# A change to a kernel

A Trainium2 kernel in raw Bass. Each change is traced through the code before it is run; then its result is given, and at the end why.

## The inputs

The reference program's inputs, by name, type and shape:

~~~text
x: float32 [3125, 256]
src: int32 [50000]
dst: int32 [50000]
edge_weight: float32 [50000]
L0_gnn_W: float32 [4, 256, 64]
L0_gnn_a_src: float32 [4, 64, 1]
L0_gnn_a_dst: float32 [4, 64, 1]
L0_mix_W_qkv: float32 [256, 384]
L0_mix_W_out: float32 [128, 256]
L0_mix_b_out: float32 [256]
L0_ffn_attention_mask: float32 [8, 1, 1, 128]
L0_ffn_wr: float32 [256, 1]
L0_ffn_br: float32 [1]
L0_ffn_w1: float32 [256, 1024]
L0_ffn_b1: float32 [1024]
L0_ffn_w2: float32 [1024, 256]
L0_ffn_b2: float32 [256]
~~~

## The kernel

This version passes the check below. Parts that the changes do not touch are left out, as marked.

~~~python
from contextlib import ExitStack
import numpy as np
import concourse.bass as bass
from concourse import mybir
P = 128
F32 = mybir.dt.float32
BF16 = mybir.dt.bfloat16
I32 = mybir.dt.int32
U16 = mybir.dt.uint16
ALU = mybir.AluOpType
ACT = mybir.ActivationFunctionType
AX = mybir.AxisListType
HEADS, OUT_F = 4, 64
MIX_HEADS, DIM_HEAD = 4, 32
NEG_SLOPE, LN_EPS, DEN_EPS = 0.2, 1e-5, 1e-10
LOWEST = -3.0e38
TILES = 4
RING = 4
LISTS = 8
BODY = 5
def gps_layer(nc, x_in, src_in, dst_in, ew_in, gw_in, gas_in, gad_in, wqkv_in, wout_in, bout_in,
              wr_in, br_in, w1_in, b1_in, w2_in, b2_in, out):
    N, D = x_in.shape
    E = src_in.shape[0]
    NB = -(-N // P)
    REST = N - (NB - 1) * P
    HF = HEADS * OUT_F
    ROW = HF + HEADS
    QK = MIX_HEADS * DIM_HEAD
    ADV = HEADS + QK
    HW = ROW + ADV
    FF = w1_in.shape[1]
    FC = FF // P
    KC = D // P
    GE = TILES * P
    NG = -(-E // GE)
    EREST = E - (NG - 1) * GE
    PAD = GE - EREST
    PREST = EREST // TILES
    LOOPS = NG // LISTS
    KSEL = max(1, int(0.5 * N))
    KK = KSEL - 1 if KSEL > 1 else 1
    assert EREST % TILES == 0 and D == HF == 256 and NB % BODY == 0 and QK == P
    htab = nc.dram_tensor("htab", (NB * P, ROW), F32, kind="Internal").ap()
    dstu_d = nc.dram_tensor("dstu_d", (NG, GE), U16, kind="Internal").ap()
    dstm_d = nc.dram_tensor("dstm_d", (NG * GE,), I32, kind="Internal").ap()
    meta_d = nc.dram_tensor("meta_d", (NG, 3), I32, kind="Internal").ap()
    low_d = nc.dram_tensor("low_d", (NG, 1), I32, kind="Internal").ap()
    w_d = nc.dram_tensor("w_d", (NB, P), F32, kind="Internal").ap()
    with ExitStack() as ctx:
        def sb(name, shape, dt=F32):
            return ctx.enter_context(nc.sbuf_tensor(name, shape, dt))
        def sem(name):
            return ctx.enter_context(nc.semaphore(name))
        ps = ctx.enter_context(nc.psum_tensor("ps", [P, 8, 512], F32))
        x = sb("x", [P, NB, D])
        acc = sb("acc", [P, NB, ROW])
        kq = sb("kq", [P, 2, NB * P])
# ... lines 59 to 79 left out
        iota = sb("iota", [P, P])
# ... lines 81 to 103 left out
        G = sb("G", [P, RING, TILES, ROW])
# ... lines 105 to 108 left out
        msg = sb("msg", [P, 2, TILES, ROW])
        oh = sb("oh", [P, 2, TILES, P])
        ohT = sb("ohT", [P, 2, GE], BF16)
        et = sb("et", [P, 2, 17])
# ... lines 113 to 116 left out
        negR = sb("negR", [P, 2])
# ... lines 118 to 126 left out
        ctxT = sb("ctxT", [P, P])
        C2 = sb("C2", [P, D])
        rden = sb("rden", [P, 2, NB, HEADS])
        wtok = sb("wtok", [P, NB])
        wprod = sb("wprod", [P, D])
# ... lines 132 to 138 left out
        rank = sb("rank", [P, NB])
        wrow = kq[:, 0, :]
        junk = kq[:, 1, :]
        wtT = sb("wtT", [NB, P])
        S = {}
        for name in ("constants_ready y_weighted gelu_table masks_ready k_padding_zero wqkv_loaded "
                     "block_iota_ready kmax_of_batch sp_go gp_go dve_go act_go deviation_ready b_out_loaded "
                     "w_loaded late_weights_loaded a_loaded w_times_a w_a_ready stats_ready mean_var_ready "
                     "rstd_ready xn_ready xn_turned xnT_ready h_projected rows_staged attn_dst_v_taken "
                     "kq_projected kq_taken b_out_added dst_loaded table_steps tables_stored ranges_loaded "
                     "last_dst_loaded padding_loaded attn_dst_split kmax_steps k_exp ksum_steps ek_turned "
                     "ek_taken context_summed context_taken c2_multiplied c2_taken mix_multiplied mix_added "
                     "edge_max logit_sum logit_leaky logit_weighted max_turned running_max max_spread "
                     "max_copied exp_ready messages_ready columns_last columns_block attn_dst_last "
                     "attn_dst_block onehot_last onehot_block summed_last summed_block added_last added_block "
                     "added_first sums_split factor_last factor_block factor_first max_kept_first "
                     "max_kept_last max_kept_block final_factors denominator_steps x1_steps weight_ready "
                     "weights_turned weights_taken weights_stored weights_spread counted rank_steps xn2_added "
                     "xn2_ready xn2_turned xn2T_ready hidden_ready gelu_ready y_ready y_taken out_staged "
                     "split_steps acc_zeroed").split():
            S[name] = sem("s_" + name)
        s_x = [sem(f"ld_x{i}") for i in range(NB // BODY)]
        s_tab = [sem(f"s_tab{i}") for i in range(BODY)]
        s_list = [sem(f"s_list{i}") for i in range(LISTS)]
        s_g = [sem(f"gathered{i}") for i in range(RING)]
        s_out = [sem(f"s_out{i}") for i in range(4)]
        FIRST_BATCHES = ((0, 1), (1, BODY - 1))
        TURN_BANKS, MIX_BANKS = (3, 4, 6), (3, 4, 6, 7)
        WT_AT = 6
        DLP = 12
        block = ctx.enter_context(nc.Block())
        def groups(step, peeled=True):
            def run(eng):
                for q in range(LISTS if peeled else 0):
                    step(q, q)
                with eng.Fori(1, LOOPS - 1):
                    for q in range(LISTS):
                        step(None, q)
                for g in range((LOOPS - 1) * LISTS, NG):
                    step(g, g % LISTS)
            return run
        numbers = iter(range(1000))
        def registers(eng, *values):
            made = []
            for v in values:
                made.append(eng.alloc_register(name=f"r{next(numbers)}"))
                eng.reg_mov(made[-1], v)
            return made
        def load_ranges(eng, regs, cursor, slot):
            eng.load([r for k in range(2) for r in regs[slot + k]], meta[0:1, bass.ds(eng.snap(cursor, min_val=0, max_val=NG // 2 - 1) * 6, 6)])
            eng.reg_add(cursor, cursor, 1)
        def blocks_of(eng, regs, slot):
            return tuple(eng.snap(r, min_val=0, max_val=NB - 1) for r in regs[slot])
        @block.sync
        def _(sp):
            with nc.allow_non_contiguous_dma(reason="weights, edge columns"):
                full = (NG - 1) * GE
                def load_tokens(i):
                    lo = i * BODY
                    if i < NB // BODY - 1:
                        sp.dma_start(x[:, lo:lo + BODY, :], x_in[lo * P:(lo + BODY) * P, :].rearrange("(b p) c -> p b c", p=P)).then_inc(s_x[i], 16)
                    else:
                        sp.dma_start(x[:, lo:NB - 1, :], x_in[lo * P:(NB - 1) * P, :].rearrange("(b p) c -> p b c", p=P)).then_inc(s_x[i], 16)
                        sp.wait_ge(S["constants_ready"], 1)
                        sp.dma_start(x[0:REST, NB - 1, :], x_in[(NB - 1) * P:N, :]).then_inc(s_x[i], 16)
                load_tokens(0)
                for kc in range(KC):
                    sp.dma_start(wbig[:, kc, 0:HF].rearrange("k (h o) -> k h o", h=HEADS),
                                 gw_in[:, kc * P:(kc + 1) * P, :].rearrange("h k o -> k h o")).then_inc(S["w_loaded"], 16)
                for which, array in enumerate((gas_in, gad_in)):
                    sp.dma_start(avec[:, which, :], array.rearrange("(a h) o b -> a (h o b)", a=1).to_broadcast([P, HF])).then_inc(S["a_loaded"], 16)
                for kc in range(KC):
                    sp.dma_start(wbig[:, kc, HW - QK:HW], wqkv_in[kc * P:(kc + 1) * P, 2 * QK:3 * QK]).then_inc(S["wqkv_loaded"], 16)
                    sp.dma_start(wqk[:, kc, :], wqkv_in[kc * P:(kc + 1) * P, 0:2 * QK]).then_inc(S["wqkv_loaded"], 16)
                load_tokens(1)
                sp.dma_start(boutb[:, :], bout_in.rearrange("(a d) -> a d", a=1).to_broadcast([P, D])).then_inc(S["b_out_loaded"], 16)
                sp.dma_start(dl[0:NG - 1, :], dst_in[0:full].rearrange("(g j) -> g j", j=GE)).then_inc(S["dst_loaded"], 16)
                sp.dma_start(dl[NG - 1:NG, 0:EREST], dst_in[full:E].rearrange("(g j) -> g j", g=1)).then_inc(S["dst_loaded"], 16)
# ... lines 217 to 227 left out
                sp.dma_start(meta[:, :], meta_d.rearrange("(a g) c -> a (g c)", a=1)).then_inc(S["ranges_loaded"], 16)
                sp.dma_start(low[:, :], low_d.rearrange("(a g) c -> a (g c)", a=1).to_broadcast([P, NG])).then_inc(S["ranges_loaded"], 16)
                sp.wait_ge(S["tables_stored"], 80)
                sp.dma_start(dlast[0:PREST, :], dst_in[full:E].rearrange("(p k) -> p k", k=TILES)).then_inc(S["last_dst_loaded"], 16)
                def store_rows(t):
                    sp.wait_ge(S["rows_staged"], t + 1)
                    sp.dma_start(htab[t * P:(t + 1) * P, :], hst[:, t % BODY, :]).then_inc(s_tab[t % BODY], 16)
                m, row = registers(sp, 4, 0)
                def step(g, q):
                    if g is None or g >= LISTS:
                        sp.wait_ge(S["onehot_last"], m)
                        sp.sem_inc(S["sp_go"], 1)
                        sp.reg_add(m, m, 1)
                    r = sp.snap(row, min_val=0, max_val=NG - 2) if g is None else g
                    last = g == NG - 1
                    sp.dma_start(dstb[:, q, :], dstu_d[bass.ds(r, 1), :].to_broadcast([P, GE])).then_inc(s_list[q], 16)
                    sp.dma_start(dmr[:, q, :], dstm_d[bass.ds(r * GE, GE)].rearrange("(p k) -> p k", k=TILES)).then_inc(s_list[q], 16)
                    for tile, array in ((srcr, src_in), (wtr, ew_in), (dcr, dst_in)):
                        if last:
                            sp.dma_start(tile[0:PREST, q, :], array[full:E].rearrange("(p k) -> p k", k=TILES)).then_inc(s_list[q], 16)
                            sp.dma_start(tile[PREST:P, q, :], array[E - PAD:E].rearrange("(p k) -> p k", k=TILES)).then_inc(S["padding_loaded"], 16)
                        else:
                            sp.dma_start(tile[:, q, :], array[bass.ds(r * GE, GE)].rearrange("(p k) -> p k", k=TILES)).then_inc(s_list[q], 16)
                    sp.reg_add(row, row, 1)
                loads = [(wout[:, :], wout_in),
                         (b2b[:, :], b2_in.rearrange("(a d) -> a d", a=1).to_broadcast([P, D])),
                         (wrb[:, :], wr_in.rearrange("d (a b) -> a (d b)", a=1).to_broadcast([P, D])),
                         (brb[:, :], br_in.rearrange("(a b) -> a b", a=1).to_broadcast([P, 1])),
                         (b1r[:, :], b1_in.rearrange("(c k) -> c k", k=P))]
                loads += [(w1[:, c, :], w1_in[c * P:(c + 1) * P, :]) for c in range(KC)]
# ... lines 258 to 267 left out
                sp.wait_ge(S["weights_stored"], 16)
                sp.dma_start(wrow, w_d.rearrange("(a b) p -> a (b p)", a=1).to_broadcast([P, NB * P])).then_inc(S["weights_spread"], 16)
                for t in range(NB):
                    rows = P if t < NB - 1 else REST
# ... lines 272 to 276 left out
        def _(gp):
            gp.memset(x[:, NB - 1, :], 0.0).then_inc(S["constants_ready"], 1)
            gp.memset(dlast[:, :], -1).then_inc(S["constants_ready"], 1)
            gp.memset(neg1[:, :], -1).then_inc(S["constants_ready"], 1)
            gp.iota(iota[:, :], [[1, P]], base=0, channel_multiplier=0, allow_small_or_imprecise_dtypes=True).then_inc(S["constants_ready"], 1)
            gp.iota(part[:, :], [[0, 1]], base=0, channel_multiplier=1, allow_small_or_imprecise_dtypes=True).then_inc(S["constants_ready"], 1)
            gp.iota(nodeid[:, :], [[P, NB]], base=0, channel_multiplier=1, allow_small_or_imprecise_dtypes=True).then_inc(S["constants_ready"], 1)
            gp.iota(blkbase[:, :], [[P, NB]], base=0, channel_multiplier=0, allow_small_or_imprecise_dtypes=True).then_inc(S["constants_ready"], 1)
            gp.memset(eps[:, :], LN_EPS).then_inc(S["constants_ready"], 1)
            gp.memset(ones[:, :], 1.0).then_inc(S["constants_ready"], 1)
            gp.memset(zrow[:, :], 0.0).then_inc(S["constants_ready"], 1)
            gp.memset(et[:, :, :], LOWEST).then_inc(S["constants_ready"], 1)
            gp.memset(Rlast[:, :], LOWEST).then_inc(S["constants_ready"], 1)
            gp.memset(fsc[:, :], 0.0).then_inc(S["constants_ready"], 1)
            gp.memset(ctxT[:, :], 0.0).then_inc(S["constants_ready"], 1)
            gp.memset(acc[:, :, :], 0.0).then_inc(S["acc_zeroed"], 1)
            for name, c in dict(attn_dst_last=1, logit_sum=1, logit_leaky=1, logit_weighted=1, edge_max=1, max_turned=2, running_max=2,
                                exp_ready=3, max_spread=3, max_copied=3, messages_ready=3, onehot_last=3, summed_last=4, factor_last=4,
                                max_kept_last=4, added_last=5, columns_block=1, attn_dst_block=1, onehot_block=1, summed_block=1,
                                added_block=1, factor_block=1, max_kept_block=1, added_first=1, factor_first=1, max_kept_first=1,
                                sums_split=2).items():
                gp.sem_inc(S[name], c)
            gp.wait_ge(S["b_out_loaded"], 16)
            for t in range(NB):
                if t == NB - BODY:
                    gp.wait_ge(S["tables_stored"], 80)
                    gp.tensor_tensor(iotab, iota[:, :].unsqueeze(1).to_broadcast([P, NB, P]), blkbase[:, :].unsqueeze(2).to_broadcast([P, NB, P]), ALU.add).then_inc(S["block_iota_ready"], 1)
                gp.wait_ge(S["xn_ready"], t + 1)
                gp.tensor_tensor(x[:, t, :], x[:, t, :], boutb[:, :], ALU.add).then_inc(S["b_out_added"], 1)
            for j in range(BODY):
                gp.wait_ge(s_tab[j], 16 * (NB // BODY))
            n, lists = registers(gp, 4, 0)
            def step(g, q):
                if q == 0:
                    gp.reg_add(lists, lists, 16 * 5)
                if g == NG - 1:
                    gp.wait_ge(S["padding_loaded"], 48)
                gp.wait_ge(s_list[q], lists)
                gp.sem_inc(S["gp_go"], 1)
                if g is None or g >= RING:
                    gp.wait_ge(S["messages_ready"], n)
                    gp.sem_inc(S["gp_go"], 1)
                    gp.reg_add(n, n, 1)
                for k in range(TILES):
                    gp.indirect_dma_start(G[:, q % RING, k, :], None, htab, bass.IndirectOffsetOnAxis(ap=srcr[:, q, k:k + 1], axis=0)).then_inc(s_g[q % RING], 16)
            groups(step)(gp)
            for t in range(NB):
                gp.wait_ge(S["xn2_ready"], t + 1)
                gp.tensor_tensor(x[:, t, :], x[:, t, :], acc[:, t, 0:D], ALU.add).then_inc(S["xn2_added"], 1)
            for t in range(NB):
                gp.wait_ge(S["y_taken"], t + 1)
# ... lines 328 to 332 left out
                gp.wait_ge(S["y_weighted"], t + 1)
                gp.tensor_tensor(ob[:, t % 4, :], ob[:, t % 4, :], x[:, t, :], ALU.add).then_inc(S["out_staged"], 1)
        @block.tensor
        def _(pe):
# ... lines 337 to 373 left out
            def add_dst(p, b, columns):
                for k in range(TILES):
                    for j in range(3):
                        m = pe.matmul(ps[:, p, 4 * k:4 * k + 4], ohT[:, columns, k:GE:TILES], ad3[:, bass.ds(b, 1), j, :].rearrange("p a h -> p (a h)"),
                                      start=False, stop=False, skip_group_check=True)
                return m
            def expand(q, ready):
                first, _, last = blocks_of(pe, regs, q)
                p = q % 2
                pe.matmul(ps[:, p, 0:16], zrow[:, 0:P], zrow[:, 0:16], start=True, stop=False, skip_group_check=True)
                with pe.If(first < last):
                    with pe.Fori(first, last) as b:
                        pe.reg_add(expanded, expanded, 1)
                        pe.wait_ge(S["columns_block"], expanded)
                        add_dst(p, b, 1).then_inc(S["attn_dst_block"], 1)
                pe.wait_ge(S["columns_last"], ready)
                add_dst(p, last, 0).then_inc(S["attn_dst_last"], 1)
            def turn(q, ready):
                pe.wait_ge(S["edge_max"], ready)
                pe.transpose(ps[0:1, 2, 0:P], rm[:, q % 2:q % 2 + 1], ident[:, :]).then_inc(S["max_turned"], 1)
            def spread(q, ready):
                pe.wait_ge(S["running_max"], ready)
                if ready is n:
                    pe.wait_ge(S["exp_ready"], n)
                pe.matmul(ps[:, 5, 0:1], ones[:, :], rg[:, q % 2:q % 2 + 1], start=True, stop=True).then_inc(S["max_spread"], 1)
            def add_messages(p, tiles=range(TILES)):
                for k in tiles:
                    m = pe.matmul(ps[:, 3 + p, 0:ROW], oh[:, p, k, :], msg[:, p, k, :], start=(k == 0), stop=(k == TILES - 1))
                return m
            def sums(q, between):
                _, start, last = blocks_of(pe, regs, q)
                p = q % 2
                pe.wait_ge(S["messages_ready"], n)
                pe.wait_ge(S["added_last"], n)
                with pe.If(start < last):
                    with pe.Fori(start, last) as b:
                        pe.wait_ge(S["added_block"], visited)
                        pe.reg_add(visited, visited, 1)
                        pe.wait_ge(S["onehot_block"], visited)
                        add_messages(p).then_inc(S["summed_block"], 1)
                pe.wait_ge(S["added_block"], visited)
                pe.wait_ge(S["onehot_last"], n)
                add_messages(p, [0])
                between()
                add_messages(p, range(1, TILES)).then_inc(S["summed_last"], 1)
            load_ranges(pe, regs, cursor, 0)
            load_ranges(pe, regs, cursor, 2)
            expand(0, 1)
            for t in range(NB + 2):
# ... lines 423 to 426 left out
                if t < NB:
# ... lines 428 to 430 left out
                    if t >= 3:
                        pe.wait_ge(S["ek_taken"], t - 2)
                    pe.transpose(ps[:, TURN_BANKS[t % 3], 0:P], kq[:, 0, t * P:(t + 1) * P], ident[:, :]).then_inc(S["ek_turned"], 1)
                if t >= 2:
                    u = t - 2
                    pe.wait_ge(S["ek_taken"], u + 1)
                    pe.matmul(ps[:, 7, 0:P], adv[:, u, HEADS:ADV], ekt[:, u % BODY, :], start=(u == 0), stop=(u == NB - 1)).then_inc(S["context_summed"], 1)
            spread(0, 3)
            turn(1, 3)
            expand(2, 3)
            pe.wait_ge(S["context_taken"], MIX_HEADS)
            pe.wait_ge(S["late_weights_loaded"], 16 * 9)
            pe.matmul(ps[:, 6, 0:D], ctxT[:, :], wout[:, :], start=True, stop=True).then_inc(S["c2_multiplied"], 1)
            pe.wait_ge(S["c2_taken"], 1)
            for t in range(NB):
                if t >= 4:
                    pe.wait_ge(S["mix_added"], t - 3)
                pe.matmul(ps[:, MIX_BANKS[t % 4], 0:D], kq[:, 1, t * P:(t + 1) * P], C2[:, :], start=True, stop=True).then_inc(S["mix_multiplied"], 1)
            pe.wait_ge(S["mix_added"], NB)
            def step(g, q):
                sums(q, lambda: spread(q + 1, n) if g is None or g + 1 < NG else None)
                if q % 2 == 1 and (g is None or g + 3 < NG):
                    load_ranges(pe, regs, cursor, (q + 3) % LISTS)
                if g is None or g + 2 < NG:
                    turn(q + 2, n)
                if g is None or g + 3 < NG:
                    expand((q + 3) % LISTS, n)
                pe.reg_add(n, n, 1)
            groups(step)(pe)
            def turn_tokens(t):
                pe.wait_ge(S["xn2_ready"], t + 1)
                if t >= 2:
                    pe.wait_ge(S["xn2T_ready"], t - 1)
                for kc in range(KC):
                    m = pe.transpose(ps[:, t % 2, kc * P:(kc + 1) * P], acc[:, t, kc * P:(kc + 1) * P], ident[:, :])
                m.then_inc(S["xn2_turned"], 1)
            def up(t):
                pe.wait_ge(S["xn2T_ready"], t + 1)
                for half in range(2):
                    if t >= 1:
                        pe.wait_ge(S["gelu_ready"], 2 * t - 1 + half)
                    for c in range(half * FC // 2, (half + 1) * FC // 2):
                        for kc in range(KC):
                            m = pe.matmul(ps[:, 2 + half, (c % 4) * P:(c % 4 + 1) * P], w1[:, kc, c * P:(c + 1) * P], xnT[:, t % BODY, kc, :],
                                          start=(kc == 0), stop=(kc == KC - 1))
                    m.then_inc(S["hidden_ready"], 1)
            def down(t):
                pe.wait_ge(S["gelu_ready"], 2 * t + 1)
                if t == 2:
                    pe.wait_ge(S["c2_taken"], 2)
                if t >= 3:
                    pe.wait_ge(S["y_taken"], t - 2)
                for c in range(FC):
                    if c == FC // 2:
                        pe.wait_ge(S["gelu_ready"], 2 * t + 2)
                    m = pe.matmul(ps[:, 4 + t % 3, 0:D], hT[:, t % 2, c, :], w2[:, c, :], start=(c == 0), stop=(c == FC - 1))
                m.then_inc(S["y_ready"], 1)
# ... lines 488 to 500 left out
        def _(act):
            act.wait_ge(S["constants_ready"], 15)
            def deviation(base, n, mvs):
                act.wait_ge(S["mean_var_ready"], mvs)
                act.activation(sd[:, base:base + n], mv[:, base:base + n, 1:2].rearrange("p a b -> p (a b)"), ACT.Sqrt, bias=eps[:, 0:1]).then_inc(S["deviation_ready"], 1)
            def evacuate_kq(t):
                act.wait_ge(S["kq_projected"], t + 1)
                act.activation(kq[:, :, t * P:(t + 1) * P], ps[:, 4 + t % 2, 0:2 * P].rearrange("p (c n) -> p c n", c=2), ACT.Copy).then_inc(S["kq_taken"], 1)
            deviation(0, BODY, BODY)
            for t in range(NB):
# ... lines 511 to 521 left out
            def exponentiate(i):
                lo, hi = i * BODY * P, min((i + 1) * BODY * P, N)
                act.activation(kq[:, 0, lo:hi], kq[:, 0, lo:hi], ACT.Exp, bias=kmax[:, 1:2], accum_out=ksums[:, i:i + 1]).then_inc(S["k_exp"], 1)
            act.wait_ge(S["kmax_steps"], 2)
            exponentiate(0)
            exponentiate(1)
            for t in range(NB):
# ... lines 529 to 531 left out
                if t >= BODY:
                    act.wait_ge(S["context_summed"], t - BODY + 1)
                act.activation(ekt[:, t % BODY, :], ps[:, TURN_BANKS[t % 3], 0:P], ACT.Copy).then_inc(S["ek_taken"], 1)
            act.wait_ge(S["ranges_loaded"], 32)
            n, n3, n5, copies, cursor, blocks, joined = registers(act, 4, 3, 5, 5, 0, 1, 1)
            regs = [registers(act, 0, 0, 0) for _ in range(LISTS)]
            def rescale(f, p, b, done, count, fdone):
                act.sem_inc(S["act_go"], 1)
                act.activation(f[:, p:p + 1], Rlast[:, bass.ds(b, 1)], ACT.Exp, bias=negR[:, p:p + 1]).then_inc(S[done], 1)
                act.wait_ge(S[done], count)
                act.sem_inc(S["act_go"], 1)
                act.activation(Rlast[:, bass.ds(b, 1)], Rsb[:, p:p + 1], ACT.Copy).then_inc(S[fdone], 1)
            def split_sums(q):
                first, start, _ = blocks_of(act, regs, q)
                with act.If(first < start):
                    act.wait_ge(S["summed_last"], n)
                    act.sem_inc(S["act_go"], 1)
                    before = act.snap(n, min_val=5, max_val=NG + 4) - 5
                    for half in range(2):
                        act.activation(parts[:, half, :], ps[:, 3 + q % 2, 0:ROW], ACT.Copy, scale=mask[:, half, bass.ds(before, 1)]).then_inc(S["sums_split"], 1)
            def step(g, q):
                p = q % 2
                if q % 2 == 0:
                    load_ranges(act, regs, cursor, q)
                first, start, last = blocks_of(act, regs, q)
                act.wait_ge(S["max_spread"], n)
                act.activation(negR[:, p:p + 1], ps[:, 5, 0:1], ACT.Copy, scale=-1.0).then_inc(S["max_copied"], 1)
                act.activation(Rsb[:, p:p + 1], ps[:, 5, 0:1], ACT.Copy).then_inc(S["max_copied"], 1)
                act.wait_ge(S["summed_last"], n3)
                act.wait_ge(S["max_copied"], copies)
                act.activation(msg[:, p, :, HF:ROW], et[:, p, 0:16].rearrange("p (k h) -> p k h", k=TILES), ACT.Exp, bias=negR[:, p:p + 1]).then_inc(S["exp_ready"], 1)
                act.wait_ge(S["added_last"], n)
                act.wait_ge(S["max_kept_last"], n)
                act.wait_ge(S["max_kept_first"], joined)
                act.sem_inc(S["act_go"], 1)
                if g != 0:
                    split_sums((q - 1) % LISTS)
                with act.If(start < last):
                    with act.Fori(start, last) as b:
                        act.wait_ge(S["added_block"], blocks)
                        act.wait_ge(S["max_kept_block"], blocks)
                        act.reg_add(blocks, blocks, 1)
                        rescale(fsc, p, b, "factor_block", blocks, "max_kept_block")
                with act.If(first < start):
                    act.reg_add(joined, joined, 1)
                    rescale(fscM, p, first, "factor_first", joined, "max_kept_first")
                act.wait_ge(S["added_block"], blocks)
                act.wait_ge(S["max_kept_block"], blocks)
                act.wait_ge(S["max_kept_first"], joined)
                rescale(fsc, p, last, "factor_last", n5, "max_kept_last")
                for r, by in ((n, 1), (n3, 1), (n5, 1), (copies, 2)):
                    act.reg_add(r, r, by)
            act.wait_ge(S["masks_ready"], 2)
            groups(step)(act)
            act.wait_ge(S["added_last"], n)
            split_sums((NG - 1) % LISTS)
            act.wait_ge(S["max_kept_last"], n)
            act.wait_ge(S["max_kept_block"], blocks)
            act.wait_ge(S["max_kept_first"], joined)
            act.activation(Fin[:, :], Rlast[:, :], ACT.Exp, bias=negR[:, (NG - 1) % 2:(NG - 1) % 2 + 1]).then_inc(S["final_factors"], 1)
            act.wait_ge(S["c2_multiplied"], 2)
            act.activation(b1[:, :], ps[:, 6, 0:FC], ACT.Copy).then_inc(S["c2_taken"], 1)
            def take_tokens(t):
                act.wait_ge(S["xn2_turned"], t + 1)
                if t >= BODY:
                    act.wait_ge(S["hidden_ready"], 2 * (t - BODY + 1))
                act.activation(xnT[:, t % BODY, :, :], ps[:, t % 2, 0:D].rearrange("p (c n) -> p c n", c=KC), ACT.Copy).then_inc(S["xn2T_ready"], 1)
            for base, n in FIRST_BATCHES:
                deviation(base, n, NB + base + n)
                if base == 0:
                    take_tokens(0)
            act.activation(negR[:, 0:1], eps[:, 0:1], ACT.Gelu_apprx_tanh).then_inc(S["gelu_table"], 1)
            for t in range(NB):
                if t + 1 < NB:
# ... lines 606 to 608 left out
                for half in range(2):
                    act.wait_ge(S["hidden_ready"], 2 * t + 1 + half)
                    for c in range(half * FC // 2, (half + 1) * FC // 2):
                        m = act.activation(hT[:, t % 2, c, :], ps[:, 2 + half, (c % 4) * P:(c % 4 + 1) * P], ACT.Gelu_apprx_tanh, bias=b1[:, c:c + 1])
                    m.then_inc(S["gelu_ready"], 1)
                if t == BODY - 2:
# ... lines 615 to 619 left out
        def _(dve):
            dve.wait_ge(S["constants_ready"], 14)
            dve.tensor_scalar(ident[:, :], iota[:, :], part[:, 0:1], None, ALU.is_equal).then_inc(S["constants_ready"], 1)
            dve.tensor_scalar(tri[:, :], iota[:, :], part[:, 0:1], None, ALU.is_lt)
            def statistics(base, n, st0):
                for j in range(n):
                    dve.bn_stats(stats[:, j, :], x[:, base + j, :]).then_inc(S["stats_ready"], 1)
                dve.wait_ge(S["stats_ready"], st0 + n)
                for j in range(n):
                    dve.bn_aggr(mv[:, base + j, :], stats[:, j, :]).then_inc(S["mean_var_ready"], 1)
            def invert(base, n, k):
                dve.wait_ge(S["deviation_ready"], k)
                dve.reciprocal(rstd[:, base:base + n], sd[:, base:base + n]).then_inc(S["rstd_ready"], 1)
                dve.wait_ge(S["rstd_ready"], k)
            def normed(t):
                return dve.tensor_scalar(xn[:, t % BODY, :], x[:, t, :], mv[:, t, 0:1], rstd[:, t:t + 1], ALU.subtract, ALU.mult)
            def evacuate_h(t):
                dve.wait_ge(S["h_projected"], t + 1)
                if t >= BODY:
                    dve.wait_ge(s_tab[t % BODY], 16 * (t // BODY))
                dve.tensor_copy(hst[:, t % BODY, :], ps[:, 2 + t % 2, 0:ROW]).then_inc(S["rows_staged"], 1)
                dve.tensor_copy(adv[:, t, :], ps[:, 2 + t % 2, ROW:HW]).then_inc(S["attn_dst_v_taken"], 1)
            dve.wait_ge(s_x[0], 16)
            statistics(0, BODY, 0)
            dve.wait_ge(S["a_loaded"], 32)
            dve.wait_ge(S["w_loaded"], 32)
            for s in range(2):
                dve.tensor_tensor(aprod[:, s, :, :], wbig[:, :, 0:HF], avec[:, s:s + 1, :].to_broadcast([P, KC, HF]), ALU.mult).then_inc(S["w_times_a"], 1)
            dve.wait_ge(S["w_times_a"], 2)
            for s in range(2):
# ... lines 650 to 654 left out
            def one_block_statistics(t):
                if t % BODY == 0:
                    dve.wait_ge(s_x[t // BODY], 16 if t < NB - BODY else 32)
                    dve.wait_ge(S["mean_var_ready"], t)
                dve.bn_stats(stats[:, t % BODY, :], x[:, t, :]).then_inc(S["stats_ready"], 1)
                if t % BODY == BODY - 1:
                    dve.wait_ge(S["stats_ready"], t + 1)
                    for j in range(BODY):
                        dve.bn_aggr(mv[:, t + 1 - BODY + j, :], stats[:, j, :]).then_inc(S["mean_var_ready"], 1)
# ... lines 664 to 666 left out
            for t in range(NB):
# ... lines 668 to 702 left out
                if j == BODY - 1:
                    dve.wait_ge(S["kq_taken"], t + 1)
                    dve.tensor_reduce(kmaxs[:, i:i + 1], kq[:, 0, i * BODY * P:min((t + 1) * P, N)], AX.X, ALU.max).then_inc(S["kmax_of_batch"], 1)
            dve.wait_ge(S["kmax_of_batch"], NB // BODY)
            dve.tensor_reduce(kmax[:, 0:1], kmaxs[:, :], AX.X, ALU.max).then_inc(S["kmax_steps"], 1)
            dve.wait_ge(S["kmax_steps"], 1)
            dve.tensor_scalar(kmax[:, 1:2], kmax[:, 0:1], -1.0, None, ALU.mult).then_inc(S["kmax_steps"], 1)
            dve.memset(kq[:, 0, N:NB * P], 0.0).then_inc(S["k_padding_zero"], 1)
            dve.wait_ge(S["attn_dst_v_taken"], NB)
            dve.tensor_copy(ad3[:, :, 0, :], adv[:, :, 0:HEADS]).then_inc(S["split_steps"], 1)
            dve.wait_ge(S["split_steps"], 1)
            dve.tensor_tensor(adr[:, :, 0, :], adv[:, :, 0:HEADS], ad3[:, :, 0, :], ALU.subtract).then_inc(S["split_steps"], 1)
            dve.wait_ge(S["split_steps"], 2)
            dve.tensor_copy(ad3[:, :, 1, :], adr[:, :, 0, :]).then_inc(S["split_steps"], 1)
            dve.wait_ge(S["split_steps"], 3)
            dve.tensor_tensor(adr[:, :, 1, :], adr[:, :, 0, :], ad3[:, :, 1, :], ALU.subtract).then_inc(S["split_steps"], 1)
            dve.wait_ge(S["split_steps"], 4)
            dve.tensor_copy(ad3[:, :, 2, :], adr[:, :, 1, :]).then_inc(S["attn_dst_split"], 1)
            dve.wait_ge(S["ranges_loaded"], 32)
            dve.wait_ge(S["acc_zeroed"], 1)
            dve.tensor_scalar(mask[:, 0, :], low[:, :], part[:, 0:1], None, ALU.is_le).then_inc(S["masks_ready"], 1)
            dve.tensor_scalar(mask[:, 1, :], low[:, :], part[:, 0:1], None, ALU.is_gt).then_inc(S["masks_ready"], 1)
# ... lines 725 to 727 left out
                def of_last():
                    dve.tensor_scalar(ohT[:, 0, :], dstb[:, q, :], nodeid[:, bass.ds(last, 1)], None, ALU.is_equal).then_inc(S["columns_last"], 1)
# ... lines 730 to 746 left out
            def look_up(q):
                if q % 2 == 0:
                    load_ranges(dve, regs, cursor, q)
                if q == 0:
                    dve.reg_add(lists, lists, 16 * 5)
            def logits(q, ready, g=None):
                p = q % 2
                e = et[:, p, 0:16]
                e16 = e.rearrange("p (k h) -> p k h", k=TILES)
                def add():
                    if q % RING == 0:
                        dve.reg_add(rows, rows, 16 * TILES)
                    dve.wait_ge(s_g[q % RING], rows)
                    if g == NG - 1:
                        dve.wait_ge(S["padding_loaded"], 48)
                    dve.wait_ge(S["attn_dst_last"], ready)
                    dve.tensor_tensor(e16, ps[:, p, 0:16].rearrange("p (k h) -> p k h", k=TILES), G[:, q % RING, :, HF:ROW], ALU.add).then_inc(S["logit_sum"], 1)
                def leak():
                    dve.wait_ge(S["logit_sum"], ready)
                    dve.scalar_tensor_tensor(out=e, in0=e, scalar=NEG_SLOPE, in1=e, op0=ALU.mult, op1=ALU.max).then_inc(S["logit_leaky"], 1)
                def weight():
                    dve.wait_ge(S["logit_leaky"], ready)
                    dve.tensor_tensor(e16, e16, wtr[:, q, :].unsqueeze(2).to_broadcast([P, TILES, HEADS]), ALU.mult).then_inc(S["logit_weighted"], 1)
                def reduce():
                    dve.wait_ge(S["logit_weighted"], ready)
                    dve.tensor_reduce(rm[:, p:p + 1], e, AX.X, ALU.max).then_inc(S["edge_max"], 1)
                return add, leak, weight, reduce
            def group_max(q, ready):
                dve.wait_ge(S["max_turned"], ready)
                before = LOWEST if ready == 3 else rg[:, (q + 1) % 2:(q + 1) % 2 + 1]
                dve.tensor_scalar(rj[:, :], ps[0:1, 2, 0:P], before, LOWEST, ALU.max, ALU.max, accum_out=rg[:, q % 2:q % 2 + 1]).then_inc(S["running_max"], 1)
            def messages(q):
                p = q % 2
                dve.wait_ge(S["exp_ready"], n)
                ex = msg[:, p, :, HF:ROW].unsqueeze(3).to_broadcast([P, TILES, HEADS, OUT_F])
                dve.tensor_tensor(msg[:, p, :, 0:HF].rearrange("p k (h o) -> p k h o", h=HEADS),
                                  G[:, q % RING, :, 0:HF].rearrange("p k (h o) -> p k h o", h=HEADS), ex, ALU.mult).then_inc(S["messages_ready"], 1)
            def add_block(b, factor, sums, done):
                a = acc[:, bass.ds(b, 1), :].rearrange("p a c -> p (a c)")
                dve.scalar_tensor_tensor(out=a, in0=a, scalar=factor, in1=sums, op0=ALU.mult, op1=ALU.add).then_inc(S[done], 1)
            def one_hot(g, q, b, done):
                d = dlast[:, :] if g == NG - 1 else dcr[:, q, :]
                dve.tensor_tensor(oh[:, q % 2, :, :], iotab[:, bass.ds(b, 1), :].to_broadcast([P, TILES, P]), d.unsqueeze(2).to_broadcast([P, TILES, P]), ALU.is_equal).then_inc(S[done], 1)
            def add_last(q, between=lambda: None):
                first, start, last = blocks_of(dve, regs, q)
                p = q % 2
                total = ps[:, 3 + p, 0:ROW]
                dve.wait_ge(S["summed_last"], n)
                dve.wait_ge(S["factor_last"], n)
                dve.wait_ge(S["added_last"], n)
                dve.wait_ge(S["added_block"], visited)
                dve.sem_inc(S["dve_go"], 1)
                with dve.If(first < start):
                    dve.reg_add(joined, joined, 1)
                    dve.reg_add(parts_made, parts_made, 2)
                    dve.wait_ge(S["factor_first"], joined)
                    dve.wait_ge(S["sums_split"], parts_made)
                    dve.sem_inc(S["dve_go"], 1)
                    add_block(first, fscM[:, p:p + 1], parts[:, 0, :], "added_first")
                    between()
                    dve.wait_ge(S["added_first"], joined)
                    dve.sem_inc(S["dve_go"], 1)
                    add_block(last, fsc[:, p:p + 1], parts[:, 1, :], "added_last")
                with dve.Else():
                    add_block(last, fsc[:, p:p + 1], total, "added_last")
                    between()
            def visit(g, q, between):
                _, start, last = blocks_of(dve, regs, q)
                with dve.If(start < last):
# ... lines 816 to 821 left out
                    with dve.Fori(start, last) as b:
                        one_hot(g, q, b, "onehot_block")
                        dve.wait_ge(S["added_block"], visited)
                        dve.reg_add(visited, visited, 1)
                        dve.wait_ge(S["summed_block"], visited)
                        dve.wait_ge(S["factor_block"], visited)
                        dve.sem_inc(S["dve_go"], 1)
                        add_block(b, fsc[:, q % 2:q % 2 + 1], ps[:, 3 + q % 2, 0:ROW], "added_block")
                    one_hot(g, q, last, "onehot_last")
                    if g is None or g + 1 < NG:
                        group_max(q + 1, n)
                    between()
                with dve.Else():
                    dve.tensor_tensor(oh[:, q % 2, :, :], iota[:, :].unsqueeze(1).to_broadcast([P, TILES, P]),
                                      dmr[:, q, :].unsqueeze(2).to_broadcast([P, TILES, P]), ALU.is_equal).then_inc(S["onehot_last"], 1)
                    if g is None or g + 1 < NG:
                        group_max(q + 1, n)
                    if g != 0:
                        add_last((q - 1) % LISTS, between)
                    else:
                        between()
            look_up(0)
            look_up(2)
            columns(0, 1)
            columns(1, 2)
            for operation in logits(0, 2):
                operation()
            group_max(0, 3)
            for operation in logits(1, 3):
                operation()
            columns(2, 3)
            dve.wait_ge(S["k_exp"], NB // BODY)
            dve.tensor_reduce(ksum[:, 0:1], ksums[:, :], AX.X, ALU.add).then_inc(S["ksum_steps"], 1)
            dve.wait_ge(S["ksum_steps"], 1)
            dve.reciprocal(ksum[:, 1:2], ksum[:, 0:1]).then_inc(S["ksum_steps"], 1)
            dve.wait_ge(S["context_summed"], NB)
            for h in range(MIX_HEADS):
                s = slice(h * DIM_HEAD, (h + 1) * DIM_HEAD)
                dve.tensor_copy(ctxT[s, s], ps[s, 7, s]).then_inc(S["context_taken"], 1)
            dve.wait_ge(S["c2_multiplied"], 1)
            dve.wait_ge(S["ksum_steps"], 2)
            dve.tensor_scalar(C2[:, :], ps[:, 6, 0:D], ksum[:, 1:2], float(DIM_HEAD) ** -0.5, ALU.mult, ALU.mult).then_inc(S["c2_taken"], 1)
            dve.wait_ge(S["b_out_added"], NB)
            for t in range(NB):
                dve.wait_ge(S["mix_multiplied"], t + 1)
                dve.tensor_tensor(x[:, t, :], ps[:, MIX_BANKS[t % 4], 0:D], x[:, t, :], ALU.add).then_inc(S["mix_added"], 1)
            def step(g, q):
                add, leak, weight, reduce = [lambda: None] * 4
                if g is None or g + 2 < NG:
                    add, leak, weight, reduce = logits((q + 2) % LISTS, n, g if g is None else g + 2)
                messages(q)
                if g is None or g + 3 < NG:
                    look_up((q + 3) % LISTS)
                visit(g, q, add)
                leak()
                if g is None or g + 3 < NG:
                    columns((q + 3) % LISTS, n, weight, reduce)
                else:
                    weight()
                    reduce()
                dve.reg_add(n, n, 1)
            dve.wait_ge(S["block_iota_ready"], 1)
            dve.wait_ge(S["last_dst_loaded"], 16)
            groups(step)(dve)
            add_last((NG - 1) % LISTS)
            dve.reg_add(n, n, 1)
            dve.wait_ge(S["added_last"], n)
            dve.wait_ge(S["added_block"], visited)
            dve.wait_ge(S["final_factors"], 1)
            fb = Fin[:, :].unsqueeze(2).to_broadcast([P, NB, HEADS])
            dve.tensor_tensor(rden[:, 0, :, :], acc[:, 0:NB, HF:ROW], fb, ALU.mult).then_inc(S["denominator_steps"], 1)
            dve.wait_ge(S["denominator_steps"], 1)
            dve.tensor_scalar(rden[:, 1, :, :], rden[:, 0, :, :], DEN_EPS, None, ALU.add).then_inc(S["denominator_steps"], 1)
            dve.wait_ge(S["denominator_steps"], 2)
            dve.reciprocal(rden[:, 0, :, :], rden[:, 1, :, :]).then_inc(S["denominator_steps"], 1)
# ... lines 897 to 899 left out
            def add_graph(base, n):
                for j in range(n):
                    t = base + j
                    r = rden[:, 1, t, :].unsqueeze(2).to_broadcast([P, HEADS, OUT_F])
                    dve.tensor_tensor(gsc[:, j, :].rearrange("p (h o) -> p h o", h=HEADS), acc[:, t, 0:HF].rearrange("p (h o) -> p h o", h=HEADS), r, ALU.mult).then_inc(S["x1_steps"], 1)
                dve.wait_ge(S["x1_steps"], 2 * base + n)
                for j in range(n):
                    t = base + j
                    dve.tensor_tensor(x[:, t, :], x[:, t, :], gsc[:, j, :], ALU.add).then_inc(S["x1_steps"], 1)
                dve.wait_ge(S["x1_steps"], 2 * (base + n))
                statistics(base, n, NB + base)
            def norm_tokens(t):
                dve.tensor_scalar(acc[:, t, 0:D], x[:, t, :], mv[:, t, 0:1], rstd[:, t:t + 1], ALU.subtract, ALU.mult).then_inc(S["xn2_ready"], 1)
            def weigh_tokens(t):
                dve.wait_ge(S["xn2_ready"], t + 1)
                if t:
                    dve.wait_ge(S["weight_ready"], t)
                dve.tensor_tensor_reduce(wprod[:, :], acc[:, t, 0:D], wrb[:, :], 1.0, brb[:, 0:1], ALU.mult, ALU.add, wtok[:, t:t + 1]).then_inc(S["weight_ready"], 1)
            def take_output(t):
                dve.wait_ge(S["y_ready"], t + 1)
                dve.wait_ge(S["xn2_added"], t + 1)
                dve.wait_ge(S["weight_ready"], t + 1)
                dve.tensor_tensor(acc[:, t, 0:D], ps[:, 4 + t % 3, 0:D], b2b[:, :], ALU.add).then_inc(S["y_taken"], 1)
            for k, (base, n) in enumerate(FIRST_BATCHES):
                add_graph(base, n)
# ... lines 925 to 938 left out
            def rank_tokens(t):
                wt = wtok[:, t:t + 1]
                lo, hi = t * P, min((t + 1) * P, N)
                if t:
                    dve.wait_ge(S["counted"], 3 * t)
                    dve.tensor_scalar(junk[:, 0:lo], wrow[:, 0:lo], wt, 0.0, ALU.is_ge, ALU.add, accum_out=cnt[:, t, 0:1]).then_inc(S["counted"], 1)
                else:
                    dve.memset(cnt[:, t, 0:1], 0.0).then_inc(S["counted"], 1)
                dve.tensor_scalar(junk[:, lo:N], wrow[:, lo:N], wt, 0.0, ALU.is_gt, ALU.add, accum_out=cnt[:, t, 1:2]).then_inc(S["counted"], 1)
                dve.scalar_tensor_tensor(out=wprod[:, 0:hi - lo], in0=wrow[:, lo:hi], scalar=wt, in1=tri[:, 0:hi - lo], op0=ALU.is_equal, op1=ALU.mult, accum_out=cnt[:, t, 2:3]).then_inc(S["counted"], 1)
                dve.wait_ge(S["counted"], 3 * t + 3)
                dve.tensor_reduce(rank[:, t:t + 1], cnt[:, t, :], AX.X, ALU.add).then_inc(S["rank_steps"], 1)
                dve.wait_ge(S["rank_steps"], 2 * t + 1)
                dve.scalar_tensor_tensor(out=mw[:, t:t + 1], in0=rank[:, t:t + 1], scalar=float(KK), in1=wt, op0=ALU.is_lt, op1=ALU.mult).then_inc(S["rank_steps"], 1)
# ... lines 953 to 962 left out
_INS = ["x", "src", "dst", "edge_weight", "L0_gnn_W", "L0_gnn_a_src", "L0_gnn_a_dst", "L0_mix_W_qkv", "L0_mix_W_out",
        "L0_mix_b_out", "L0_ffn_wr", "L0_ffn_br", "L0_ffn_w1", "L0_ffn_b1", "L0_ffn_w2", "L0_ffn_b2"]
def kernel(**inputs):
# ... lines 966 to 969 left out
    for name in _INS:
        a = np.ascontiguousarray(inputs[name])
        arrays[f"in_{name}"] = a
        args.append(nc.dram_tensor(f"in_{name}", a.shape, mybir.dt.from_np(a.dtype), kind="ExternalInput").ap())
    out = nc.dram_tensor("out_0", inputs["x"].shape, F32, kind="ExternalOutput").ap()
# ... lines 975 to 978 left out
~~~

## The check

Each version is built for the chip and then run in the instruction-level simulator with its race detector on. The run must end, and the outputs must be finite and agree with the reference within bounds. A version can fail by a data race, a semaphore race, a deadlock, NaN or inf, wrong values, a read of memory that it has not written, or a refusal by the build. The simulator fills memory that was never written with NaN and refuses most reads of bytes that still belong to an earlier tile. The race detector takes semaphore waits and drains, with what follows from them, as order. Queue order serves between TensorE's matmuls and transposes, except in the row-tile case below; on another engine it does not order a compute instruction's write after an earlier compute instruction's read, whatever the distance. It also counts as data races, when nothing orders them, two engines on one PSUM bank and 32-partition quadrant, reads included; two matmuls from different row tiles of one tiling mode into one bank and quadrant; and two Pool instructions in which different Q7 cores both read or both write the same 16 partitions, the cores being counted from each operand's start partition. A wait on an engine's compute instruction covers its earlier compute instructions. Most reads of SBUF or PSUM bytes last written under another tensor's name are refused, padding included.

## Change 1, to the kernel above

~~~diff
--- before.py
+++ after.py
@@ -155,15 +155,17 @@
                      "max_kept_last max_kept_block final_factors denominator_steps x1_steps weight_ready "
                      "weights_turned weights_taken weights_stored weights_spread counted rank_steps xn2_added "
                      "xn2_ready xn2_turned xn2T_ready hidden_ready gelu_ready y_ready y_taken out_staged "
-                     "split_steps acc_zeroed").split():
+                     "split_steps acc_zeroed iota_taken").split():
             S[name] = sem("s_" + name)
         s_x = [sem(f"ld_x{i}") for i in range(NB // BODY)]
         s_tab = [sem(f"s_tab{i}") for i in range(BODY)]
         s_list = [sem(f"s_list{i}") for i in range(LISTS)]
         s_g = [sem(f"gathered{i}") for i in range(RING)]
         s_out = [sem(f"s_out{i}") for i in range(4)]
+        exq = ps[:, 7, 256:256 + 8 * TILES].rearrange("p (s k h) -> p s k h", s=2, k=TILES)
+        iotap = ps[:, 7, 384:512]
         FIRST_BATCHES = ((0, 1), (1, BODY - 1))
-        TURN_BANKS, MIX_BANKS = (3, 4, 6), (3, 4, 6, 7)
+        TURN_BANKS, MIX_BANKS = (3, 4, 6), (3, 4, 6)
         WT_AT = 6
         DLP = 12
         block = ctx.enter_context(nc.Block())
@@ -443,9 +445,9 @@
             pe.matmul(ps[:, 6, 0:D], ctxT[:, :], wout[:, :], start=True, stop=True).then_inc(S["c2_multiplied"], 1)
             pe.wait_ge(S["c2_taken"], 1)
             for t in range(NB):
-                if t >= 4:
-                    pe.wait_ge(S["mix_added"], t - 3)
-                pe.matmul(ps[:, MIX_BANKS[t % 4], 0:D], kq[:, 1, t * P:(t + 1) * P], C2[:, :], start=True, stop=True).then_inc(S["mix_multiplied"], 1)
+                if t >= 3:
+                    pe.wait_ge(S["mix_added"], t - 2)
+                pe.matmul(ps[:, MIX_BANKS[t % 3], 0:D], kq[:, 1, t * P:(t + 1) * P], C2[:, :], start=True, stop=True).then_inc(S["mix_multiplied"], 1)
             pe.wait_ge(S["mix_added"], NB)
             def step(g, q):
                 sums(q, lambda: spread(q + 1, n) if g is None or g + 1 < NG else None)
@@ -559,7 +561,9 @@
                 act.activation(Rsb[:, p:p + 1], ps[:, 5, 0:1], ACT.Copy).then_inc(S["max_copied"], 1)
                 act.wait_ge(S["summed_last"], n3)
                 act.wait_ge(S["max_copied"], copies)
-                act.activation(msg[:, p, :, HF:ROW], et[:, p, 0:16].rearrange("p (k h) -> p k h", k=TILES), ACT.Exp, bias=negR[:, p:p + 1]).then_inc(S["exp_ready"], 1)
+                e = et[:, p, 0:16].rearrange("p (k h) -> p k h", k=TILES)
+                act.activation(msg[:, p, :, HF:ROW], e, ACT.Exp, bias=negR[:, p:p + 1])
+                act.activation(exq[:, p, :, :], e, ACT.Exp, bias=negR[:, p:p + 1]).then_inc(S["exp_ready"], 1)
                 act.wait_ge(S["added_last"], n)
                 act.wait_ge(S["max_kept_last"], n)
                 act.wait_ge(S["max_kept_first"], joined)
@@ -582,6 +586,7 @@
                 for r, by in ((n, 1), (n3, 1), (n5, 1), (copies, 2)):
                     act.reg_add(r, r, by)
             act.wait_ge(S["masks_ready"], 2)
+            act.wait_ge(S["iota_taken"], 1)
             groups(step)(act)
             act.wait_ge(S["added_last"], n)
             split_sums((NG - 1) % LISTS)
@@ -778,7 +783,7 @@
             def messages(q):
                 p = q % 2
                 dve.wait_ge(S["exp_ready"], n)
-                ex = msg[:, p, :, HF:ROW].unsqueeze(3).to_broadcast([P, TILES, HEADS, OUT_F])
+                ex = exq[:, p, :, :].unsqueeze(3).to_broadcast([P, TILES, HEADS, OUT_F])
                 dve.tensor_tensor(msg[:, p, :, 0:HF].rearrange("p k (h o) -> p k h o", h=HEADS),
                                   G[:, q % RING, :, 0:HF].rearrange("p k (h o) -> p k h o", h=HEADS), ex, ALU.mult).then_inc(S["messages_ready"], 1)
             def add_block(b, factor, sums, done):
@@ -832,7 +837,7 @@
                         group_max(q + 1, n)
                     between()
                 with dve.Else():
-                    dve.tensor_tensor(oh[:, q % 2, :, :], iota[:, :].unsqueeze(1).to_broadcast([P, TILES, P]),
+                    dve.tensor_tensor(oh[:, q % 2, :, :], iotap.unsqueeze(1).to_broadcast([P, TILES, P]),
                                       dmr[:, q, :].unsqueeze(2).to_broadcast([P, TILES, P]), ALU.is_equal).then_inc(S["onehot_last"], 1)
                     if g is None or g + 1 < NG:
                         group_max(q + 1, n)
@@ -858,13 +863,14 @@
             for h in range(MIX_HEADS):
                 s = slice(h * DIM_HEAD, (h + 1) * DIM_HEAD)
                 dve.tensor_copy(ctxT[s, s], ps[s, 7, s]).then_inc(S["context_taken"], 1)
+            dve.tensor_copy(iotap, iota[:, :]).then_inc(S["iota_taken"], 1)
             dve.wait_ge(S["c2_multiplied"], 1)
             dve.wait_ge(S["ksum_steps"], 2)
             dve.tensor_scalar(C2[:, :], ps[:, 6, 0:D], ksum[:, 1:2], float(DIM_HEAD) ** -0.5, ALU.mult, ALU.mult).then_inc(S["c2_taken"], 1)
             dve.wait_ge(S["b_out_added"], NB)
             for t in range(NB):
                 dve.wait_ge(S["mix_multiplied"], t + 1)
-                dve.tensor_tensor(x[:, t, :], ps[:, MIX_BANKS[t % 4], 0:D], x[:, t, :], ALU.add).then_inc(S["mix_added"], 1)
+                dve.tensor_tensor(x[:, t, :], ps[:, MIX_BANKS[t % 3], 0:D], x[:, t, :], ALU.add).then_inc(S["mix_added"], 1)
             def step(g, q):
                 add, leak, weight, reduce = [lambda: None] * 4
                 if g is None or g + 2 < NG:
@@ -881,6 +887,7 @@
                     reduce()
                 dve.reg_add(n, n, 1)
             dve.wait_ge(S["block_iota_ready"], 1)
+            dve.wait_ge(S["iota_taken"], 1)
             dve.wait_ge(S["last_dst_loaded"], 16)
             groups(step)(dve)
             add_last((NG - 1) % LISTS)
~~~

### Trace

1. The diff, hunk by hunk.
 - Semaphores and views: adds `iota_taken`; `exq` is bank 7, columns 256 to 287; `iotap` is bank 7, columns 384 to 511; `MIX_BANKS` drops bank 7.
 - Tensor mix loop: three banks, wait `mix_added >= t - 2` from t = 3.
 - Scalar `step`: two exponentials, one into `msg[..., HF:ROW]`, one into `exq`; only the second increments `exp_ready`.
 - Scalar prologue: waits `iota_taken >= 1`.
 - Vector `messages`: `ex` comes from `exq`.
 - Vector `visit`, Else branch: the one-hot reads `iotap`.
 - Vector prologue: copies `iota` to `iotap`; mix additions use `t % 3`; waits `iota_taken`.

2. Views and shapes. `8 * TILES` is 32 = 2 × 4 × 4, so `s=2, k=4, h=4` fits, and `exq[:, p, :, :]` is [128, 4, 4] like `e`. Both ranges lie inside the 512 columns of bank 7 and are disjoint from columns 0 to 127, where the context product lives. One more semaphore on 124 stays below the 256 on the core, of which some are reserved.

3. Operand legality. `exq` and `iotap` are written as fp32 by ScalarE and VectorE, which the Trainium skill's PSUM page allows for 4-byte dtypes. That page also says a VectorE instruction may take at most one tensor from PSUM. In `messages` the other input is `G`, in SBUF; in the one-hot it is `dmr`, in SBUF; the copy reads `iota` from SBUF. The broadcast in `messages` has strides 4, 1, 0 in place of ROW, 1, 0, so the dimension count is unchanged. Legal.

4. Mix loop. t = 0, 1, 2 use banks 3, 4, 6 with no wait on `mix_added`. Banks 3, 4 and 6 last held turned keys read by ScalarE; the token loop waited `ek_taken, u + 1` up to u = NB - 1. Bank 6 then held the C2 product, closed by `pe.wait_ge(S["c2_taken"], 1)`. At t = 3 bank 3 returns and the wait is `mix_added >= 1`, token 0 added. At t = 4 it is 2, token 1 added, bank 4. At t = NB - 1 the wait is NB - 3, which covers token NB - 4, the previous owner. The reader indexes `MIX_BANKS[t % 3]` too, so both sides agree.

5. First write of `iotap`. Does TensorE still touch bank 7 then? `dve.wait_ge(S["context_summed"], NB)` stands before the `ctxT` copies, and the last context matmul is the one with u = NB - 1. Afterwards the printed TensorE writes go to banks 5, 2, 0/1, 6, the mix banks 3, 4, 6 and, in the loop, 3 and 4. The `ctxT` reads and this copy share VectorE and use disjoint columns. `iota` itself was awaited through `constants_ready`. Nothing overlaps.

6. First ScalarE write of bank 7. `act.wait_ge(S["iota_taken"], 1)` precedes `groups(step)(act)`. A wait on the copy covers the earlier `ctxT` reads. VectorE reaches the copy without needing any group step from ScalarE: its waits before it are `k_exp` and `context_summed`, which ScalarE's prologue feeds. No cycle arises.

7. The main question: can ScalarE write `exq` for group g while VectorE reads bank 7 for group g - 1? The parity halves differ, but the bank and quadrants are the same, so a bank conflict would count. ScalarE's direct wait `summed_last >= n3` (3 + g, seeded with 4) only covers group g - 2, which is not enough by itself. The other wait is `max_spread >= n`, 4 + g, seeded 3: this needs the spread for group g. For g ≥ 1 that matmul is issued in `between()` inside TensorE's `sums` for g - 1, where n = 3 + g.

8. Before that call `sums` has executed `pe.wait_ge(S["messages_ready"], n)` and `pe.wait_ge(S["onehot_last"], n)`. `messages_ready` is seeded 3, so 3 + g means messages of g - 1 are finished. `onehot_last` is seeded 3, so 3 + g means the one-hot of g - 1 is finished. Hence both VectorE reads of bank 7 in group g - 1 precede the spread, the spread precedes `max_spread`, and that precedes the exponentials of g. With g = 1: messages 4, one-hot 4, `max_spread` 5. A middle trip, g = 20: 23, 23, 24. The last, g = NG - 1, follows the same counts. For g = 0 no such read exists and step 6 applies.

9. The opposite direction: does VectorE read bank 7 during the write of g? After the one-hot of g - 1 its next access to bank 7 is `messages(g)`, behind `exp_ready >= n` (3 seeds plus g + 1). The one-hot of g follows it, and the exponentials of g + 1 wait for that one-hot. Between them `group_max` reads bank 2, `add_last` banks 3 or 4, `add` bank 0 or 1. In the multi-block branch the one-hots read `iotab`, not bank 7. The alternation is complete.

10. The exponential without an increment. `exp_ready` sits on the second activation, and a wait on it covers the first. TensorE reads `msg[..., HF:ROW]` after `messages_ready`, which follows `exp_ready`. The second read of `et` is equally covered before `logits(g + 2)` rewrites that parity, since `add` runs after `messages(g)`. `negR` of the same parity is rewritten at g + 2, after a spread that waited `exp_ready`. The increment count stays one per group, so the seeds remain right.

11. Overwrites of `iotap`. The exponentials write columns 256 to 287 and no printed matmul returns to bank 7 during the loop, so the copied numbers last. VectorE waits `iota_taken` before its own groups, which orders the read after the write. Values: fp32 copies of 0 to 127 and the same exponentials, so the results do not change.

12. Left out: parts of the projection, `columns`, `visit` and the weight turning after the loop. Earlier users of bank 7 would precede the last context product; a later one after the loop cannot be seen here. The verdict does not rest on them.

13. Weighing: the riskiest new access is ScalarE's write of `exq` for g against VectorE's reads of bank 7 for g - 1. It is closed by `pe.wait_ge(S["onehot_last"], n)` ahead of `between()`, through `max_spread`. No fault remains from the printed lines; the forecast is that the version passes.

Verdict before the run: it passes the check (chance of passing: 90 in 100).

### Result

The version passed the check. It also gave the right result on a Trainium2 chip.

## Why change 1 passed

A near version failed with a data race:

~~~text
RaceCondition: Single-core race (core 0)
WRITE(et) without proper synchronization with prior op READ(et) which is Activation instruction #89, but this WRITE is only synchronized with Activation instructions through #88.
Prior Instruction I-6155 : ACT Activation out=[dt.float32@msg_set+256:[[2080, 128], [260, 4], [1, 4]]] in=[dt.float32@et_set:[[34, 128], [1, 16]], dt.float32@negR_set:[[2, 128], [1, 1]], 1, 0] func=ActivationFunctionType.Exp  update:S[s_exp_columns]++1
[cut]
~~~

From that version to this one:

~~~diff
--- before.py
+++ after.py
@@ -156,5 +156,5 @@
                      "weights_turned weights_taken weights_stored weights_spread counted rank_steps xn2_added "
                      "xn2_ready xn2_turned xn2T_ready hidden_ready gelu_ready y_ready y_taken out_staged "
-                     "split_steps acc_zeroed exp_columns iota_taken").split():
+                     "split_steps acc_zeroed iota_taken").split():
             S[name] = sem("s_" + name)
         s_x = [sem(f"ld_x{i}") for i in range(NB // BODY)]
@@ -294,5 +294,5 @@
             gp.memset(acc[:, :, :], 0.0).then_inc(S["acc_zeroed"], 1)
             for name, c in dict(attn_dst_last=1, logit_sum=1, logit_leaky=1, logit_weighted=1, edge_max=1, max_turned=2, running_max=2,
-                                exp_ready=3, exp_columns=3, max_spread=3, max_copied=3, messages_ready=3, onehot_last=3, summed_last=4, factor_last=4,
+                                exp_ready=3, max_spread=3, max_copied=3, messages_ready=3, onehot_last=3, summed_last=4, factor_last=4,
                                 max_kept_last=4, added_last=5, columns_block=1, attn_dst_block=1, onehot_block=1, summed_block=1,
                                 added_block=1, factor_block=1, max_kept_block=1, added_first=1, factor_first=1, max_kept_first=1,
@@ -407,5 +407,4 @@
                 p = q % 2
                 pe.wait_ge(S["messages_ready"], n)
-                pe.wait_ge(S["exp_columns"], n)
                 pe.wait_ge(S["added_last"], n)
                 with pe.If(start < last):
@@ -564,6 +563,6 @@
                 act.wait_ge(S["max_copied"], copies)
                 e = et[:, p, 0:16].rearrange("p (k h) -> p k h", k=TILES)
+                act.activation(msg[:, p, :, HF:ROW], e, ACT.Exp, bias=negR[:, p:p + 1])
                 act.activation(exq[:, p, :, :], e, ACT.Exp, bias=negR[:, p:p + 1]).then_inc(S["exp_ready"], 1)
-                act.activation(msg[:, p, :, HF:ROW], e, ACT.Exp, bias=negR[:, p:p + 1]).then_inc(S["exp_columns"], 1)
                 act.wait_ge(S["added_last"], n)
                 act.wait_ge(S["max_kept_last"], n)
~~~

Each exponential reads `et[:, p, 0:16]`, and VectorE later rewrites that half: `add` of group g + 2 writes `e16` in the parity of group g. Where no `factor_block` or `sums_split` wait (both signalled after the exponentials) comes before `add`, the only printed order is `dve.wait_ge(S["exp_ready"], n)` in `messages`, which runs before `visit` calls `add`. In this version `exp_ready` is incremented by the later activation, into `exq`, so the wait also covers the earlier activation into `msg[:, p, :, HF:ROW]`. Deciding rule, from the check: a wait on an engine's compute instruction covers its earlier compute instructions, not its later ones.

The near version swapped the two. `exq` carried `exp_ready` and the `msg` exponential came after it with `exp_columns`, which TensorE waited for in `sums` and VectorE did not. The message names that second activation (ACT, `update:S[s_exp_columns]++1`, reading `et_set`) as #89, with the write synchronized only through #88. The writer is not named; likely it is the `logit_sum` addition, and #88 likely the `exq` activation. `attn_dst_last`, awaited in `add`, does not help: that expansion is issued before TensorE's `exp_columns` wait for group g.

Bank 7 stays separate through `onehot_last` and `messages_ready` ahead of `spread`.

The trace in hindsight. Step 10 decided it: `exp_ready` on the second activation covers the first, so the `et` reads end before `add` rewrites that half. Steps 7 to 9 close the bank 7 alternation, and their counts hold on recount (g = 20: 23, 23, 24).

Step 6 is false in "VectorE's waits before it are `k_exp` and `context_summed`": `ksum_steps`, `max_turned` and the waits inside `logits` and `columns` also precede the copy. No printed one needs a ScalarE group step, so its conclusion stands. The PE and DVE start value of `n` is in left-out lines; steps 7 and 8 rest on 4, which fits the seeds. The pass settles the doubt in step 12 about unseen users of bank 7 for this run.

To carry over. When one activation is split into two that read the same buffer, check that the semaphore awaited by the buffer's next writer is incremented by the later of the two or by a later compute instruction of that engine, or that this writer's waits otherwise cover both.
